# A change to a kernel

A Trainium2 kernel in raw Bass for eight cores. Each change is traced through the code before it is run; then its result is given, and at the end why.

## The inputs

From the reference program:

~~~python
kernel_name = 'mk_recurrent_d1_jaxref_1024_9f5075'
def setup_inputs(seed: int = 0):
    np.random.seed(seed)
    _w = jnp.asarray
    def _L0_attn_setup():
        import jax, jax.numpy as jnp
        import numpy as np
        DECAY_MIN = 0.9
        DECAY_MAX = 0.999
        def _reference_tuple_inner(x, Wq, Wk, Wv, Wo, bo, Wg, bg, decay_param):
            B, L, D = x.shape
            M = Wq.shape[1]
            decay = DECAY_MIN + jax.nn.sigmoid(decay_param) * (DECAY_MAX - DECAY_MIN)
            q = x @ Wq
            k = x @ Wk
            v = x @ Wv
            gates = jax.nn.sigmoid(x @ Wg + bg)[..., 0]
            S0 = jnp.zeros((B, M, M), x.dtype)
            def scan_fn(S, inp):
                q_t, k_t, v_t, g_t = inp
                gk = k_t * g_t[:, None]
                gv = v_t * g_t[:, None]
                S = decay * S + gk[:, :, None] * gv[:, None, :]
                out_t = jnp.einsum('bd,bde->be', q_t, S)
                return (S, out_t)
            S_final, outs = jax.lax.scan(scan_fn, S0, (q.transpose(1, 0, 2), k.transpose(1, 0, 2), v.transpose(1, 0, 2), gates.T))
            outs = outs.transpose(1, 0, 2)
            y = outs @ Wo + bo
            return (y, S_final)
        key = jax.random.key(seed)
        ks = jax.random.split(key, 6)
        B, L, D, M = (8, 4096, 1024, 64)
        s = 0.02
        return {'x': jax.random.normal(ks[0], (B, L, D), jnp.float32), 'Wq': jax.random.normal(ks[1], (D, M), jnp.float32) * s, 'Wk': jax.random.normal(ks[2], (D, M), jnp.float32) * s, 'Wv': jax.random.normal(ks[3], (D, M), jnp.float32) * s, 'Wo': jax.random.normal(ks[4], (M, D), jnp.float32) * s, 'bo': jnp.zeros((D,), jnp.float32), 'Wg': jax.random.normal(ks[5], (D, 1), jnp.float32) * s, 'bg': jnp.zeros((1,), jnp.float32), 'decay_param': jnp.full((1,), 0.5, jnp.float32)}
    _L0_attn_in = _L0_attn_setup()
    def _L0_ffn_setup():
        import jax, jax.numpy as jnp
        import numpy as np
        DIM = 1024
        HIDDEN = 3072
        SCALE = 1.0 / 127.0
        def _dequant(w_int, dtype):
            return w_int.astype(dtype) * jnp.asarray(SCALE, dtype)
        key = jax.random.key(seed)
        k_x, k_g, k_u, k_d = jax.random.split(key, 4)
        x = jax.random.normal(k_x, (4, 2048, DIM), dtype=jnp.float32)
        w_gate = jax.random.randint(k_g, (HIDDEN, DIM), -127, 128, dtype=jnp.int32)
        w_up = jax.random.randint(k_u, (HIDDEN, DIM), -127, 128, dtype=jnp.int32)
        w_down = jax.random.randint(k_d, (DIM, HIDDEN), -127, 128, dtype=jnp.int32)
        return {'x': x, 'w_gate': w_gate, 'w_up': w_up, 'w_down': w_down}
    _L0_ffn_in = _L0_ffn_setup()
    _d = {
        "L0_attn_x": _L0_attn_in["x"],
        "L0_attn_Wq": _L0_attn_in["Wq"],
        "L0_attn_Wk": _L0_attn_in["Wk"],
        "L0_attn_Wv": _L0_attn_in["Wv"],
        "L0_attn_Wo": _L0_attn_in["Wo"],
        "L0_attn_bo": _L0_attn_in["bo"],
        "L0_attn_Wg": _L0_attn_in["Wg"],
        "L0_attn_bg": _L0_attn_in["bg"],
        "L0_attn_decay_param": _L0_attn_in["decay_param"],
        "L0_ffn_w_gate": _L0_ffn_in["w_gate"],
        "L0_ffn_w_up": _L0_ffn_in["w_up"],
        "L0_ffn_w_down": _L0_ffn_in["w_down"],
    }
    _x0 = _d["L0_attn_x"]
    _d["L0_attn_x"] = jax.random.normal(jax.random.fold_in(jax.random.key(seed), 1), (4, 4096, 1024), dtype=_x0.dtype)
    del _x0
    return _d
~~~

## The kernel

This version passes the check below. Parts that the changes do not touch are left out, as marked.

~~~python
import numpy as np
import ml_dtypes
from contextlib import ExitStack
import concourse.bass as bass
import concourse.mybir as mybir
from concourse.bass_utils import run_bass_kernel_spmd
F32 = mybir.dt.float32
F16 = mybir.dt.float16
BF16 = mybir.dt.bfloat16
I32 = mybir.dt.int32
AF = mybir.ActivationFunctionType
OP = mybir.AluOpType
D = 1024
M = 64
H = 3072
N = 2048
NH = N // 2
NCH = N // 128
HCH = NCH // 2
NDC = D // 128
NHC = H // 128
WC = 194
NXS = 4
NGU = 5
NPAIR = NHC // 2
NCST = 64 + 192 + 4 + NCH + 2
QS = float(np.float32(1.0 / 127.0))
HS = 2.0 ** -7
EPS = 1e-5
DECAY_MIN, DECAY_MAX = 0.9, 0.999
SIDE = ("tr", "cw", "kvg", "qkT", "px", "S0", "score", "recur")
PLAIN = [(0, 0), (1, 0), (0, 1), (1, 1)]
DSEQ = [(0, 1), (0, 5), (0, 2), (0, 6), (1, 1), (0, 7), (0, 3), (0, 4), (1, 5), (1, 6), (1, 2), (1, 7), (1, 3), (1, 4)]
DSEQ += [(P, m) for P in range(2, 8) for m in (1, 5, 6, 2, 7, 3, 4)]
def down_stage(half, hooks, norms):
    out = []
    for k, (P, m) in enumerate(DSEQ[28 * half:28 * half + 28]):
        p = P % 4
        sums = lambda *which: [("SD", (P + 1, i)) for i in which] if p < 3 else []
        tail = lambda n: [("dres", (P, n)), ("dst", (P, n))]
        out.append(("dp", (P, m)))
        out += norms.get(k, [])
# ... lines 43 to 75 left out
def stage_order():
# ... lines 77 to 89 left out
    order += [("gate", 3), ("plain", 3), ("up", 3), ("h", 3), ("TS_1", 1), ("kvg", 5), ("kvg_ev", 5),
              ("wd_load", 0), ("wd_load", 1), ("decay_2", 0)]
    slots = [[] for _ in range(4 * NPAIR)]
    slots[4] = [("kvg", 6), ("kvg_ev", 6), ("cw", 0)]
    slots[5] = [("kvg", 7), ("kvg_ev", 7)]
    slots[8] = [("gates_0", 0)]
    slots[10] = [("gates_1", 0)]
    slots[12] = [("kvs_v", 0)]
    slots[16] = [("kvs_k", 0)]
    for i in range(16):
        slots[max(4, 3 + 2 * i)].append(("px_sq", i))
        slots[5 + 2 * i].append(("px", i))
        if i % 2 == 1 and i // 2 + 2 < 8:
            slots[5 + 2 * i].append(("px_load", i // 2 + 2))
    for c in range(HCH):
        slots[10 + 2 * c].append(("qkT", c))
    slots[36] += [("px_gates_0", 0)]
    slots[37] += [("px_gates_1", 0)]
    slots[40] += [("px_gates_2", 0)]
# ... lines 109 to 128 left out
    hooks = {0: [("recur", 4)], 1: [("score", 5), ("mask", 5)], 3: [("recur", 5)], 4: [("score", 6), ("mask", 6)],
             6: [("recur", 6), ("score", 7), ("mask", 7)], 8: [("recur", 7)]}
    hook = lambda k: hooks.setdefault(k, [])
    at = (7, 8, 9, 11, 12, 13, 15, 16)
    norms = {at[j] + 2: [("norm", 8 + j)] for j in range(1, 8)}
# ... lines 134 to 143 left out
    for i in range(4):
        hook(21 + i).append(("T_half", i))
    hook(26).extend([("S_half", 0), ("qkT", 8)])
    hook(27).extend([("S_half", 1), ("qkT", 9)])
    order += down_stage(0, hooks, norms)
    slots = [[] for _ in range(4 * NPAIR)]
    for c in range(2, HCH):
        slots[c].append(("qkT", 8 + c))
    slots[2].append(("gates_0", 1))
    slots[4].append(("gates_1", 1))
    slots[6].append(("kvs_v", 1))
    slots[7].append(("kvs_k", 1))
    for k in range(HCH):
        slots[12 + 3 * k] += [("score", 8 + k), ("mask", 8 + k)]
        slots[14 + 3 * k] += [("recur", 8 + k)]
# ... lines 159 to 168 left out
def build_nc():
    nc = bass.Bass("TRN2", target_bir_lowering=False)
    xpfm = nc.dram_tensor("xpfm", [8, 128, NDC * 256], F32, kind="ExternalInput").ap()
    xtm = nc.dram_tensor("xtm", [N, D], F32, kind="ExternalInput").ap()
    wall = nc.dram_tensor("wall", [128, NDC * WC], F32, kind="ExternalInput").ap()
    wob = nc.dram_tensor("wob", [M + 1, D], F32, kind="ExternalInput").ap()
    wgu = nc.dram_tensor("wgu", [NHC, 128, 2048], I32, kind="ExternalInput").ap()
    wdt = nc.dram_tensor("wdt", [NHC, 128, 1024], I32, kind="ExternalInput").ap()
    cst = nc.dram_tensor("cst", [128, NCST], F32, kind="ExternalInput").ap()
    out = nc.dram_tensor("out", [N, D], F32, kind="ExternalOutput").ap()
    order = stage_order()
    with ExitStack() as stack:
        E_ = stack.enter_context
        sb = lambda name, shape, dt: E_(nc.sbuf_tensor(name, shape, dt))
        xnT = sb("xnT", [128, NDC * NH], F16)
        wd = sb("wd", [128, NHC * 1024], F16)
        hT = sb("hT", [128, NHC * NH], F16)
        gu = [sb(f"gu{i}", [128, 2048], F16) for i in range(NGU)]
        xs = [sb(f"xs{i}", [128, D], F32) for i in range(NXS)]
        xnt_all = sb("xnt_all", [128, 2 * D], F16)
        xpsq_all = sb("xpsq_all", [128, 2 * D], BF16)
        S_w = [sb(f"S_w{i}", [128, 1024], F16) for i in range(4)]
        m5 = [sb(f"m5_{i}", [128, 512], F32) for i in range(2)]
        wa = sb("wa", [128, NDC * WC], BF16)
        wo = sb("wo", [M + 1, D], BF16)
        kv = sb("kv", [128, HCH * 128], BF16)
        kvs = sb("kvs", [128, HCH * 128], BF16)
        kvp = sb("kvp", [128, NCH * 128], BF16)
        qtk = sb("qtk", [128, HCH * 64], BF16)
        qkT = sb("qkT", [M, HCH * 256], BF16)
        outsa = sb("outsa", [M + 1, NH], BF16)
        pt = [sb(f"pt{i}", [128, 128], BF16) for i in range(2)]
        S_bf = [sb(f"S_bf{i}", [M, M], BF16) for i in range(2)]
        sg_all = sb("sg_all", [128, 3 * 512], F32)
        xr = [sb(f"xr{i}", [128, D], F32) for i in range(2)]
        con = sb("con", [128, NCST], F32)
        pw = sb("pw", [128, 4 + NCH], F32)
        cwn = sb("cwn", [128, 129], F32)
        bst = [sb(f"bst{i}", [128, 12], F32) for i in range(2)]
        mv = sb("mv", [128, 2 * NCH], F32)
        ve = sb("ve", [128, NCH], F32)
        rs = sb("rs", [128, NCH], F32)
# ... lines 211 to 214 left out
        t16 = [sb(f"t16_{i}", [128, NCH], F32) for i in range(6)]
        g8 = sb("g8", [128, NCH], F32)
        gw8 = sb("gw8", [128, NCH], F32)
        gd8 = sb("gd8", [128, NCH], F32)
        e8 = [sb(f"e8_{i}", [128, HCH], F32) for i in range(3)]
        econst = sb("econst", [128, 1], F32)
        mhalf = sb("mhalf", [128, 1], F32)
# ... lines 222 to 225 left out
        xpsq = [xpsq_all[:, D * i:D * i + D] for i in range(2)]
        SD_home = [xpsq_all[:].bitcast(F16), kvp[:].bitcast(F16)]
        T_w = [t[:].bitcast(F16) for t in xs]
        xp = [t[:].bitcast(BF16) for t in xr]
        sg = [sg_all[:, 512 * i:512 * i + 512] for i in range(3)]
        id16 = con[:, 0:64].bitcast(F16)
        idb, tril, mean_w = (con[:, 64 * i:64 * i + 64].bitcast(BF16) for i in range(1, 4))
        kbf = con[:, 64:256].bitcast(BF16)
        pexp = con[:, 256:260 + NCH]
        decb, bgb = con[:, 260 + NCH:261 + NCH], con[:, 261 + NCH:262 + NCH]
        bank = [E_(nc.psum_tensor(f"bank{i}", [128, 512], F32)) for i in range(8)]
        W_A, W_B, W_D = bank[4:6], bank[0:2], bank[2:4]
        sem = lambda name: E_(nc.semaphore(name))
# ... lines 239 to 292 left out
        dve_kvp = sem("dve_kvp")
        dve_S0 = sem("dve_S0")
        dve_mask = sem("dve_mask")
        dve_state = sem("dve_state")
# ... lines 297 to 304 left out
        dve_dadd = sem("dve_dadd")
        pool_dec = sem("pool_dec")
        pool_pw = sem("pool_pw")
        pool_rs = sem("pool_rs")
        pool_nb = sem("pool_nb")
        pool_e = sem("pool_e")
        pool_prs = sem("pool_prs")
        pool_pe = sem("pool_pe")
        pool_res = sem("pool_res")
        def x_tile(i):
            if 4 <= i < 8:
                return wd[:, (i + 4) * 2048:(i + 5) * 2048].bitcast(F32)
            return xs[i % NXS][:]
        def x_landed(i):
            return (ld_x[i], 16) if i < 8 else (ld_x[i % NXS], 16 * (i // NXS))
        def xnT_by_act(i):
            return i in (1, 6) or i >= 8
        def xnT_done(i):
            if xnT_by_act(i):
                return act_xnT, sum(xnT_by_act(j) for j in range(i + 1))
            return dve_xnT, sum(not xnT_by_act(j) for j in range(i + 1))
        def read_out(stage, i):
            if stage == "tr":
                return xnT_done(i)
            sem_of = {"cw": dve_cw, "kvg": dve_kvg, "qkT": act_qkT, "px": dve_px, "S0": dve_S0,
                      "score": dve_mask, "recur": dve_state}
            return sem_of[stage], i + 1
        side_bank, side_free, at = {}, {}, [None, None]
# ... lines 333 to 339 left out
        def gu_loads(idx):
            return 16 * (idx // NGU + 1)
        def hcols(hc, n0, n):
            return slice(hc * NH + n0, hc * NH + n0 + n)
        DGROUP = ((0, 0), (1, 1), (0, 1), (1, 0))
        def dprod(P, m):
            return DSEQ.index((P, m)) + 1
# ... lines 347 to 362 left out
        def TD_copy(i, d):
            return bass.AP(hT, 2 * d * NH + (i - 2) * 256, [[NHC * NH, 128], [NH, 2], [1, 256]])
        def TD_copied(P, i):
            return (i == 2 and P in (2, 3)) or (i in (3, 4) and P == 3)
        def wd_cols(hc, dh, n):
            if n == 1:
                return wd[:, hc * 1024 + dh * 512:hc * 1024 + dh * 512 + 512]
            return bass.AP(wd, hc * 1024 + dh * 512, [[NHC * 1024, 128], [1024, n], [1, 512]])
        def td_done(half, i):
            return ((6, 9, 12, 15), (6, 21, 24, 27))[half][i - 1]
        def sd_done(P, i):
            return 18 * (P // 4) + 4 * (P % 4) + 2 + i
        def SD_chunks(i, d, n):
            if i < 3:
                return SD_home[i - 1][:, d * 128:(d + n) * 128]
            return S_w[(2 if i == 3 else 0) + d // 8][:, d % 8 * 128:(d % 8 + n) * 128]
        def res_added(f):
            return (pool_res, f + 1) if f < 16 else (dve_res, f - 15)
        D_A, D_B, D_D = bank[4:6], bank[0], bank[2]
        D_WO = [bank[1], bank[3], bank[1], bank[3]]
        block = stack.enter_context(nc.Block())
        @block.tensor
        def _(pe):
            def gate(k):
                hc, nh = PLAIN[k]
                if nh == 0:
                    pe.wait_ge(ld_gate[hc % NGU], gu_loads(hc))
                if hc == 0:
                    pe.wait_ge(*xnT_done((1, 6)[nh]))
                    pe.wait_ge(*xnT_done(nh * 4 + 3))
                if k >= 3:
                    pe.wait_ge(act_silu, k - 2)
                    pe.wait_ge(dve_h, k - 2)
                for dc in range(NDC):
                    mm = pe.matmul(out=bank[2 * (k % 3)][:], lhsT=gu[hc % NGU][:, dc * 128:(dc + 1) * 128],
                                   rhs=xnT[:, dc * NH + nh * 512:dc * NH + nh * 512 + 512],
                                   start=(dc == 0), stop=(dc == NDC - 1))
                mm.then_inc(pe_gate, 1)
            def up(k):
                hc, nh = PLAIN[k]
                if nh == 0:
                    pe.wait_ge(ld_up[hc % NGU], gu_loads(hc))
                for dc in range(NDC):
                    mm = pe.matmul(out=bank[2 * (k % 3) + 1][:],
                                   lhsT=gu[hc % NGU][:, 1024 + dc * 128:1024 + (dc + 1) * 128],
                                   rhs=xnT[:, dc * NH + nh * 512:dc * NH + nh * 512 + 512],
                                   start=(dc == 0), stop=(dc == NDC - 1))
                mm.then_inc(pe_up, 1)
            def product(out, weight, moving, start):
                for d in range(4):
                    mm = pe.matmul(out=out[:], lhsT=weight(d), rhs=moving(d), start=(start and d == 0),
                                   stop=(d == 3), skip_group_check=True)
                return mm
            def win(k):
# ... lines 417 to 419 left out
                A = lambda m, r, c: lambda d: buf[r - 1][:, m * 1024 + (4 * c - 4 + d) * 128:
                                                         m * 1024 + (4 * c - 3 + d) * 128]
                B = lambda r, c: lambda d: xnT[:, (4 * r - 4 + d) * NH + (c - 1) * 512:
                                               (4 * r - 4 + d) * NH + c * 512]
                S = lambda i, m: lambda d: S_w[i - 1][:, m * 512 + d * 128:m * 512 + (d + 1) * 128]
                T = lambda i: lambda d: T_w[i - 1][:, d * 512:(d + 1) * 512]
                if q == 0:
# ... lines 427 to 429 left out
                    else:
                        pe.wait_ge(act_silu, 4 * g)
                    product(W_A[0], A(0, 1, 1), B(1, 1), True).then_inc(pe_m1, 1)
                    product(W_D[0], S(1, 0), T(1), True).then_inc(pe_m5, 1)
                    if g == NPAIR:
                        pe.wait_ge(act_final, 16)
                        pe.wait_ge(dve_sg, 16)
                    else:
                        pe.wait_ge(dve_h, 4 * g)
                    product(W_A[1], A(1, 1, 1), B(1, 1), True).then_inc(pe_m1, 1)
                    product(W_D[1], S(1, 1), T(1), True).then_inc(pe_m5, 1)
                elif q == 1:
                    pe.wait_ge(dve_S, 4 * w + 2)
                    pe.wait_ge(act_seed, 4 * w + 1)
                    product(W_A[0], S(2, 0), T(2), False).then_inc(pe_m6, 1)
                    product(W_B[0], A(0, 1, 2), B(2, 1), False).then_inc(pe_m2, 1)
                    pe.wait_ge(act_seed, 4 * w + 3)
                    product(W_A[1], S(2, 1), T(2), False).then_inc(pe_m6, 1)
                    product(W_B[1], A(1, 1, 2), B(2, 1), False).then_inc(pe_m2, 1)
                elif q == 2:
                    if first:
                        pe.wait_ge(dve_S, 4 * w + 4)
                    pe.wait_ge(dve_add, 4 * w + 1)
                    product(W_A[0], S(3, 0), T(3), False).then_inc(pe_m7, 1)
                    product(W_D[0], S(4, 0), B(2, 2), False).then_inc(pe_m3, 1)
                    pe.wait_ge(dve_add, 4 * w + 2)
                    product(W_A[1], S(3, 1), T(3), False).then_inc(pe_m7, 1)
                else:
                    if first:
                        pe.wait_ge(dve_T, 4 * half + 4)
                    pe.wait_ge(dve_add, 4 * w + 3)
                    product(W_A[0], A(0, 2, 2), T(4), False).then_inc(pe_m4, 1)
                    product(W_D[1], S(4, 1), B(2, 2), False).then_inc(pe_m3, 1)
                    pe.wait_ge(dve_add, 4 * w + 4)
                    product(W_A[1], A(1, 2, 2), T(4), False).then_inc(pe_m4, 1)
            def dproduct(out, h, w, start, d0=0, d1=12):
                for d in range(d0, d1):
                    mm = pe.matmul(out=out[:], lhsT=h(d), rhs=w(d), start=(start and d == 0),
                                   stop=(d == 11), skip_group_check=True)
                return mm
            def wo_product(P, n):
                r, dh = DGROUP[n]
                f, c = 4 * P + n, 2 * P + r
                if f == 0:
                    pe.wait_ge(ld_wo, 16)
                if f >= 2:
                    pe.wait_ge(dve_sg, f - 1)
                pe.wait_ge(dve_state, c + 1)
                pe.matmul(out=D_WO[n][:], lhsT=outsa[:, c % 8 * 128:(c % 8 + 1) * 128],
                          rhs=wo[:, dh * 512:(dh + 1) * 512], start=True, stop=True).then_inc(pe_wo, 1)
            def dp(P, m):
                half, p = P // 4, P % 4
                hblk = lambda r, c: lambda d: hT[:, hcols(12 * (c - 1) + d, (2 * p + r - 1) * 128, 128)]
                wblk = lambda r: lambda d: wd_cols(12 * (r - 1) + d, r - 1, 1)
                B21 = lambda d: wd_cols(12 + d, 0, 1)
                sums = lambda i: lambda d: SD_chunks(i, d, 1)
                tsum = lambda i: lambda d: TD_copy(i, d) if TD_copied(P, i) else TD_home(half, i, d, 1)
                A = D_A[p % 2]
                if m == 1:
# ... lines 489 to 492 left out
                    if P == 0:
                        pe.wait_ge(ld_wd[0], 16 * 12)
                        pe.wait_ge(ld_wd[1], 16 * 12)
                    mm = dproduct(A, hblk(1, 1), wblk(1), True)
                elif m == 5:
                    if p == 0:
# ... lines 499 to 502 left out
                    pe.wait_ge(dve_SD, sd_done(P, 1))
                    mm = dproduct(D_D, sums(1), tsum(1), True)
                elif m == 6:
                    pe.wait_ge(act_dseed, 2 * P + 1)
# ... lines 507 to 510 left out
                    pe.wait_ge(dve_SD, sd_done(P, 2))
                    mm = dproduct(A, sums(2), tsum(2), False)
                elif m == 2:
                    pe.wait_ge(act_dseed, 2 * P + 1)
                    mm = dproduct(D_B, hblk(1, 2), B21, False)
                elif m == 7:
                    pe.wait_ge(dve_dadd, 2 * P + 1)
# ... lines 518 to 521 left out
                    pe.wait_ge(dve_SD, sd_done(P, 3))
                    mm = dproduct(A, sums(3), tsum(3), False)
                elif m == 3:
                    pe.wait_ge(dve_SD, sd_done(P, 4))
                    mm = dproduct(D_D, sums(4), wblk(2), False)
                else:
                    pe.wait_ge(dve_dadd, 2 * P + 2)
                    if p == 0:
                        pe.wait_ge(dve_TD, td_done(half, 4))
                    elif P == 3:
                        pe.wait_ge(ld_tc[2], 16 * 3)
                    dproduct(A, hblk(2, 2), tsum(4), False, 0, 6)
                    wo_product(P, 3)
                    mm = dproduct(A, hblk(2, 2), tsum(4), False, 6, 12)
                mm.then_inc(pe_dprod, 1)
            pe.wait_ge(ld_const, 16)
            for stage, i in order:
                ps = side_bank.get((stage, i))
                if (stage, i) in side_free:
                    pe.wait_ge(*side_free[stage, i])
                if stage == "warm":
                    for n in range(i):
                        pe.matmul(out=bank[7][:, 0:384], lhsT=idb, rhs=kbf, start=True, stop=True)
                elif stage == "tr":
                    if 4 <= i < 8:
                        pe.wait_ge(*xnT_done(i - 2))
                    pe.wait_ge(act_norm, i + 1)
                    for dc in range(NDC):
                        mm = pe.transpose(out=ps.bitcast(F16)[:, dc * 128:(dc + 1) * 128],
                                          in_=xnt[i % 2][:, dc * 128:(dc + 1) * 128],
                                          identity=id16)
                    mm.then_inc(pe_tr, 1)
                elif stage == "cw":
                    for dc in range(NDC):
                        mm = pe.matmul(out=ps[:, 0:129], lhsT=mean_w,
                                       rhs=wa[:, dc * WC:dc * WC + 129],
                                       start=(dc == 0), stop=(dc == NDC - 1))
                    mm.then_inc(pe_cw, 1)
                elif stage == "kvg":
                    if i == 0:
                        pe.wait_ge(ld_wa, 16)
                    pe.wait_ge(*xnT_done(i))
                    for dc in range(NDC):
                        c0 = dc * NH + (i % 8) * 128
                        mm = pe.matmul(out=ps[:, 0:WC], lhsT=xnT[:, c0:c0 + 128],
                                       rhs=wa[:, dc * WC:(dc + 1) * WC],
                                       start=(dc == 0), stop=(dc == NDC - 1))
                    mm.then_inc(pe_kvg, 1)
                elif stage == "qkT":
                    c = i % 8
                    pe.wait_ge(dve_kvg, i + 1)
                    pe.transpose(out=ps.bitcast(BF16)[0:M, 0:128], in_=qtk[:, c * 64:(c + 1) * 64],
                                 identity=idb)
                    pe.transpose(out=ps.bitcast(BF16)[0:M, 128:256],
                                 in_=kv[:, c * 128:c * 128 + 64],
                                 identity=idb).then_inc(pe_qkT, 1)
                elif stage == "px":
                    t, c0 = i // 2, i % 2 * 1024
                    if i % 2 == 0:
                        pe.wait_ge(ld_xp[t % 2], 16 * (t // 2 + 1))
                    for dc in range(NDC):
                        pe.matmul(out=ps[:, 0:130], lhsT=xp[t % 2][:, c0 + dc * 128:c0 + (dc + 1) * 128],
                                  rhs=wa[:, dc * WC:dc * WC + 130],
                                  start=(dc == 0), stop=(dc == NDC - 1))
                    pe.wait_ge(act_pxsq, i + 1)
                    for dc in range(NDC):
                        mm = pe.matmul(out=ps[:, 130:131], lhsT=xpsq[i % 2][:, dc * 128:(dc + 1) * 128],
                                       rhs=wa[:, 129:130],
                                       start=(dc == 0), stop=(dc == NDC - 1))
                    mm.then_inc(pe_px, 1)
                elif stage == "S0":
                    pe.wait_ge(dve_kvp, 2)
                    for cc in range(NCH):
                        mm = pe.matmul(out=ps[0:M, 0:M], lhsT=kvp[:, cc * 128:cc * 128 + 64],
                                       rhs=kvp[:, cc * 128 + 64:(cc + 1) * 128],
                                       start=(cc == 0), stop=(cc == NCH - 1))
                    mm.then_inc(pe_S0, 1)
                elif stage == "score":
                    c = i % 8
                    pe.wait_ge(act_qkT, i + 1)
                    pe.matmul(out=ps[:, 0:128], lhsT=qkT[:, c * 256 + 128:(c + 1) * 256],
                              rhs=qkT[:, c * 256:c * 256 + 128],
                              start=True, stop=True).then_inc(pe_score, 1)
                elif stage == "recur":
                    c = i % 8
                    pe.wait_ge(dve_mask, i + 1)
                    if c == 0:
                        pe.wait_ge(dve_kvs, i // 8 + 1)
                    if i == 0:
                        pe.wait_ge(dve_S0, 1)
                    else:
                        pe.wait_ge(dve_state, i)
                    v_c = kvs[:, c * 128 + 64:(c + 1) * 128]
                    pe.matmul(out=ps[0:M, 0:128], lhsT=v_c, rhs=pt[i % 2][:], start=True, stop=False)
                    pe.matmul(out=ps[0:M, 0:128], lhsT=S_bf[i % 2][:],
                              rhs=qkT[:, c * 256:c * 256 + 128], start=False, stop=True)
                    pe.matmul(out=ps[0:M, 128:192], lhsT=kvs[:, c * 128:c * 128 + 64], rhs=v_c,
                              start=True, stop=True).then_inc(pe_recur, 1)
                elif stage == "gate":
                    gate(i)
                elif stage == "up":
                    up(i)
                elif stage == "win":
                    win(i)
                elif stage == "dp":
                    dp(*i)
# ... lines 628 to 630 left out
        def _(v):
            def B_blk(r, c):
                return bass.AP(xnT, (4 * r - 4) * NH + (c - 1) * 512, [[NDC * NH, 128], [NH, 4], [1, 512]])
            def A_blk(g, r, c):
                return bass.AP(gu[(2 * g + r - 1) % NGU], (4 * c - 4) * 128,
                               [[2048, 128], [1024, 2], [1, 512]])
            def wait_weights(g, r):
                idx = 2 * g + r - 1
                v.wait_ge(ld_gate[idx % NGU], gu_loads(idx))
                v.wait_ge(ld_up[idx % NGU], gu_loads(idx))
            def S1(g):
                wait_weights(g, 1)
                wait_weights(g, 2)
                v.tensor_tensor(out=S_w[0][:], in0=A_blk(g, 2, 1), in1=A_blk(g, 2, 2),
                                op=OP.add).then_inc(dve_S, 1)
            def S2(g):
                v.wait_ge(dve_S, 4 * (g - 1) + 1)
                v.tensor_tensor(out=S_w[1][:], in0=S_w[0][:], in1=A_blk(g, 1, 1),
                                op=OP.subtract).then_inc(dve_S, 1)
            def S3(g):
                v.tensor_tensor(out=S_w[2][:], in0=A_blk(g, 1, 1), in1=A_blk(g, 2, 1),
                                op=OP.subtract).then_inc(dve_S, 1)
            def S4(g):
                v.wait_ge(dve_S, 4 * (g - 1) + 2)
                v.tensor_tensor(out=S_w[3][:], in0=A_blk(g, 1, 2), in1=S_w[1][:],
                                op=OP.subtract).then_inc(dve_S, 1)
            def h_of(g, r, c, up, silu):
                v.scalar_tensor_tensor(out=hT[:, hcols((2 * g + r - 1) % NHC, (c - 1) * 512, 512)],
                                       in0=up, scalar=QS * HS, in1=silu, op0=OP.mult,
                                       op1=OP.mult).then_inc(dve_h, 1)
            def h_blk(P, r, c, d, n):
                return bass.AP(hT, (12 * (c - 1) + d) * NH + (2 * (P % 4) + r - 1) * 128,
                               [[NHC * NH, 128], [NH, n], [1, 128]])
            def SD_1(P, d, n):
                v.tensor_tensor(out=SD_chunks(1, d, n), in0=h_blk(P, 2, 1, d, n), in1=h_blk(P, 2, 2, d, n),
                                op=OP.add).then_inc(dve_SD, 1)
            def SD_2(P, d, n):
                v.tensor_tensor(out=SD_chunks(2, d, n), in0=SD_chunks(1, d, n), in1=h_blk(P, 1, 1, d, n),
                                op=OP.subtract).then_inc(dve_SD, 1)
            def SD_3(P):
                for d, n in ((0, 8), (8, 4)):
                    op = v.tensor_tensor(out=SD_chunks(3, d, n), in0=h_blk(P, 1, 1, d, n), in1=h_blk(P, 2, 1, d, n),
                                         op=OP.subtract)
                op.then_inc(dve_SD, 1)
            def SD_4(P):
                v.wait_ge(dve_SD, sd_done(P, 2))
                for d, n in ((0, 8), (8, 4)):
                    op = v.tensor_tensor(out=SD_chunks(4, d, n), in0=h_blk(P, 1, 2, d, n), in1=SD_chunks(2, d, n),
                                         op=OP.subtract)
                op.then_inc(dve_SD, 1)
# ... lines 681 to 729 left out
            def add_C12(P):
                v.wait_ge(act_dseed, 2 * P + 2)
                v.wait_ge(pe_dprod, dprod(P, 6))
                v.tensor_tensor(out=D_D[:], in0=D_A[P % 2][:], in1=m5[P % 2][:], op=OP.add).then_inc(dve_dadd, 1)
            def add_C22(P):
                v.wait_ge(pe_dprod, dprod(P, 7))
                v.tensor_tensor(out=m5[P % 2][:], in0=D_A[P % 2][:], in1=m5[P % 2][:],
                                op=OP.add).then_inc(dve_dadd, 1)
            def dfin(P, n):
                r, dh = DGROUP[n]
                f, chunk, cols = 4 * P + n, 2 * P + r, slice(dh * 512, (dh + 1) * 512)
                v.wait_ge(act_final, f + 1)
                v.wait_ge(pe_wo, f + 1)
                v.tensor_tensor(out=sg[f % 3], in0=sg[f % 3], in1=D_WO[n][:], op=OP.mult).then_inc(dve_sg, 1)
                if P >= 4:
                    v.wait_ge(ld_res[r], 16 * (chunk // 2 + 1))
                    v.wait_ge(dve_sg, f + 1)
                    v.tensor_tensor(out=xr[r][:, cols], in0=sg[f % 3], in1=xr[r][:, cols],
                                    op=OP.add).then_inc(dve_res, 1)
            def T_sum(half, i):
                out, in0, in1 = ((T_w[0], B_blk(1, 2), B_blk(1, 1)), (T_w[1], B_blk(2, 2), T_w[0]),
                                 (T_w[2], B_blk(2, 2), B_blk(1, 2)), (T_w[3], B_blk(2, 1), T_w[1]))[i]
                if i in (1, 3):
                    v.wait_ge(dve_T, 4 * half + (1 if i == 1 else 2))
                v.tensor_tensor(out=out, in0=in0, in1=in1, op=OP.subtract).then_inc(dve_T, 1)
# ... lines 755 to 757 left out
            for stage, i in order:
                ps = side_bank.get((stage, i))
                if stage == "stats":
                    v.wait_ge(*x_landed(i))
# ... lines 762 to 769 left out
                elif stage == "ev" and not xnT_by_act(i):
                    v.wait_ge(pe_tr, i + 1)
                    v.tensor_copy(out=bass.AP(xnT, (i % 8) * 128, [[NDC * NH, 128], [NH, NDC], [1, 128]]),
                                  in_=side_bank["tr", i].bitcast(F16)[:]).then_inc(dve_xnT, 1)
                elif stage == "decay_1":
# ... lines 775 to 782 left out
                                    op1=OP.add).then_inc(dve_dcy, 1)
                elif stage == "cw":
                    v.wait_ge(pe_cw, 1)
                    v.tensor_copy(out=cwn[:], in_=ps[:, 0:129]).then_inc(dve_cw, 1)
                elif stage == "kvg_ev":
                    c, ps = i % 8, side_bank["kvg", i]
                    if i == 0:
                        v.wait_ge(pool_pw, 1)
                    v.wait_ge(pe_kvg, i + 1)
                    v.tensor_copy(out=kv[:, c * 128:(c + 1) * 128], in_=ps[:, 0:128])
                    v.tensor_copy(out=zo[:, i:i + 1], in_=ps[:, 128:129])
                    v.tensor_scalar(out=qtk[:, c * 64:(c + 1) * 64], in0=ps[:, 130:194],
                                    scalar1=pw[:, 0:1], scalar2=None,
                                    op0=OP.mult).then_inc(dve_kvg, 1)
                elif stage == "gates_0":
                    v.wait_ge(dve_kvg, 8 * (i + 1))
                    v.wait_ge(ld_const, 16)
                    v.tensor_scalar(out=e8[0][:], in0=zo[:, 8 * i:8 * i + 8], scalar1=bgb,
                                    scalar2=None, op0=OP.add).then_inc(dve_zn, 1)
                elif stage == "gates_1":
                    hs = slice(8 * i, 8 * i + 8)
                    v.wait_ge(pool_e, i + 1)
                    v.tensor_scalar(out=e8[2][:], in0=e8[1][:], scalar1=1.0, scalar2=None,
                                    op0=OP.add).then_inc(dve_gate, 1)
                    v.wait_ge(dve_gate, 3 * i + 1)
                    v.reciprocal(out=g8[:, hs], in_=e8[2][:]).then_inc(dve_gate, 1)
                    v.wait_ge(dve_gate, 3 * i + 2)
                    v.tensor_scalar(out=gw8[:, hs], in0=g8[:, hs], scalar1=pw[:, 1:2], scalar2=None,
                                    op0=OP.mult)
                    v.tensor_scalar(out=gd8[:, hs], in0=g8[:, hs], scalar1=pw[:, 2:3], scalar2=None,
                                    op0=OP.mult).then_inc(dve_gate, 1)
                elif stage in ("kvs_v", "kvs_k"):
                    half_of = lambda t, c0: bass.AP(t, c0, [[HCH * 128, 128], [128, HCH], [1, 64]])
                    per_token = lambda t: bass.AP(t, 8 * i, [[NCH, 128], [1, HCH], [0, 64]])
                    if stage == "kvs_v":
                        v.wait_ge(dve_gate, 3 * i + 3)
                        v.tensor_tensor(out=half_of(kvs, 64), in0=half_of(kv, 64), in1=per_token(g8),
                                        op=OP.mult)
                    else:
                        v.tensor_tensor(out=half_of(kvs, 0), in0=half_of(kv, 0), in1=per_token(gw8),
                                        op=OP.mult).then_inc(dve_kvs, 1)
                elif stage == "px":
                    v.wait_ge(pe_px, i + 1)
                    if i == 0:
                        v.wait_ge(dve_cw, 1)
                    v.tensor_copy(out=su[:, 2 * i:2 * i + 2], in_=ps[:, 129:131]).then_inc(dve_su, 1)
                    v.wait_ge(dve_su, i + 1)
                    v.scalar_tensor_tensor(out=kvp[:, i * 128:(i + 1) * 128], in0=cwn[:, 0:128],
                                           scalar=su[:, 2 * i:2 * i + 1], in1=ps[:, 0:128],
                                           op0=OP.mult, op1=OP.add)
                    v.scalar_tensor_tensor(out=zp[:, i:i + 1], in0=cwn[:, 128:129],
                                           scalar=su[:, 2 * i:2 * i + 1], in1=ps[:, 128:129],
                                           op0=OP.mult, op1=OP.add).then_inc(dve_px, 1)
                elif stage == "px_gates_0":
                    sums = bass.AP(su, 0, [[2 * NCH, 128], [2, NCH]])
                    squares = bass.AP(su, 1, [[2 * NCH, 128], [2, NCH]])
                    v.wait_ge(dve_px, NCH)
                    v.tensor_scalar(out=t16[0][:], in0=sums, scalar1=1.0 / D, scalar2=None,
# ... lines 841 to 872 left out
                                    op=OP.mult).then_inc(dve_pstep, 1)
                elif stage == "px_scale":
                    v.wait_ge(dve_pstep, 9)
                    v_half = bass.AP(kvp, 1024 * i + 64, [[NCH * 128, 128], [128, 8], [1, 64]])
                    v.tensor_tensor(out=v_half, in0=v_half,
                                    in1=bass.AP(t16[5], 8 * i, [[NCH, 128], [1, 8], [0, 64]]),
                                    op=OP.mult).then_inc(dve_kvp, 1)
                elif stage == "S0":
                    v.wait_ge(pe_S0, 1)
                    v.tensor_copy(out=S_bf[0][:], in_=ps[0:M, 0:M]).then_inc(dve_S0, 1)
                elif stage == "mask":
                    v.wait_ge(pe_score, i + 1)
                    v.scalar_tensor_tensor(out=pt[i % 2][:], in0=side_bank["score", i][:, 0:128],
                                           scalar=gd8[:, i:i + 1], in1=tril,
                                           op0=OP.mult, op1=OP.mult).then_inc(dve_mask, 1)
                elif stage == "recur":
                    v.wait_ge(pe_recur, i + 1)
                    c = i % 8
                    if i >= 8:
                        v.wait_ge(pe_wo, i - 7)
                    v.tensor_copy(out=outsa[0:M, c * 128:(c + 1) * 128], in_=ps[0:M, 0:128])
                    v.scalar_tensor_tensor(out=S_bf[1 - i % 2][:], in0=S_bf[i % 2][:],
                                           scalar=pw[0:M, 3:4], in1=ps[0:M, 128:192],
                                           op0=OP.mult, op1=OP.add).then_inc(dve_state, 1)
                elif stage == "h":
                    hc, nh = PLAIN[i]
                    v.wait_ge(act_silu, i + 1)
                    v.wait_ge(pe_up, i + 1)
                    v.scalar_tensor_tensor(out=hT[:, hcols(hc, nh * 512, 512)],
                                           in0=bank[2 * (i % 3) + 1][:], scalar=QS * HS,
                                           in1=sg[i % 2], op0=OP.mult,
# ... lines 904 to 997 left out
        def _(s):
            def dsilu(P, n):
                f = 4 * P + n
                if n == 1:
                    s.wait_ge(dve_dadd, 2 * P + 2)
                else:
                    s.wait_ge(pe_dprod, dprod(P, (2, 0, 3, 4)[n]))
                if f >= 3:
                    s.wait_ge(*res_added(f - 3))
                s.activation(out=sg[f % 3], in_=(D_B, m5[P % 2], D_D, D_A[P % 2])[n][:], func=AF.Silu,
                             scale=QS / HS).then_inc(act_final, 1)
# ... lines 1009 to 1011 left out
            for stage, i in order:
                ps = side_bank.get((stage, i))
                if stage == "norm":
                    s.wait_ge(pool_nb, i + 1)
# ... lines 1016 to 1019 left out
                elif stage == "ev" and xnT_by_act(i):
                    s.wait_ge(pe_tr, i + 1)
                    if i == 8:
                        s.wait_ge(pe_dprod, dprod(1, 6))
                        s.wait_ge(ld_tc[0], 16)
                    s.activation(out=bass.AP(xnT, (i % 8) * 128, [[NDC * NH, 128], [NH, NDC], [1, 128]]),
                                 in_=side_bank["tr", i].bitcast(F16)[:], func=AF.Copy).then_inc(act_xnT, 1)
                elif stage == "qkT":
                    c = i % 8
                    s.wait_ge(pe_qkT, i + 1)
                    s.activation(out=qkT[:, c * 256:(c + 1) * 256], in_=ps.bitcast(BF16)[0:M, 0:256],
                                 func=AF.Copy).then_inc(act_qkT, 1)
                elif stage == "px_sq":
                    t = i // 2
                    if i % 2 == 0:
                        s.wait_ge(ld_xp[t % 2], 16 * (t // 2 + 1))
                    if i >= 2:
                        s.wait_ge(pe_px, i - 1)
                    s.activation(out=xpsq[i % 2], in_=xp[t % 2][:, i % 2 * 1024:i % 2 * 1024 + 1024],
                                 func=AF.Square).then_inc(act_pxsq, 1)
# ... lines 1040 to 1088 left out
                elif stage == "tcopy_act":
                    s.wait_ge(pe_dprod, dprod(0, 4))
                    s.dma_start(out=bass.AP(hT, 0, [[NHC * NH, 128], [NH, 24], [1, 256]]),
                                in_=TD_home(0, 2, 0, 12)).then_inc(ld_tc[0], 16)
        @block.gpsimd
        def _(g):
            def load_gate(idx):
                g.dma_start(out=gu[idx % NGU][:, 0:1024],
                            in_=wgu[idx % NHC][:, 0:1024]).then_inc(ld_gate[idx % NGU], 16)
            def load_up(idx):
                g.dma_start(out=gu[idx % NGU][:, 1024:2048],
                            in_=wgu[idx % NHC][:, 1024:2048]).then_inc(ld_up[idx % NGU], 16)
            for stage, i in order:
# ... lines 1102 to 1112 left out
                    g.tensor_tensor(out=dtmp[0][:], in0=econst[:], in1=decb,
                                    op=OP.pow).then_inc(pool_dec, 1)
                elif stage == "decay_1":
                    g.wait_ge(dve_dcy, 3)
                    g.tensor_tensor(out=pw[:, 0:4], in0=bass.AP(dcy, 0, [[1, 128], [0, 4]]),
                                    in1=pexp[:, 0:4], op=OP.pow).then_inc(pool_pw, 1)
                elif stage == "decay_2":
                    g.tensor_tensor(out=pw[:, 4:4 + NCH], in0=bass.AP(dcy, 0, [[1, 128], [0, NCH]]),
                                    in1=pexp[:, 4:4 + NCH], op=OP.pow).then_inc(pool_pw, 1)
                elif stage == "stats":
                    g.wait_ge(dve_ve, i + 1)
                    g.tensor_tensor(out=rs[:, i:i + 1], in0=ve[:, i:i + 1], in1=mhalf[:],
                                    op=OP.pow).then_inc(pool_rs, 1)
                    g.wait_ge(pool_rs, i + 1)
                    g.tensor_scalar(out=nb[:, i:i + 1], in0=mv[:, 2 * i:2 * i + 1], scalar1=rs[:, i:i + 1],
                                    scalar2=-1.0, op0=OP.mult, op1=OP.mult).then_inc(pool_nb, 1)
                elif stage == "gates_0":
                    g.wait_ge(dve_zn, i + 1)
                    g.tensor_tensor(out=e8[1][:], in0=bass.AP(econst, 0, [[1, 128], [0, HCH]]),
                                    in1=e8[0][:], op=OP.pow).then_inc(pool_e, 1)
                elif stage == "px_gates_0":
                    g.wait_ge(dve_pve, 1)
                    g.tensor_tensor(out=t16[2][:], in0=t16[1][:],
                                    in1=bass.AP(mhalf, 0, [[1, 128], [0, NCH]]),
                                    op=OP.pow).then_inc(pool_prs, 1)
                elif stage == "px_gates_1":
                    g.wait_ge(dve_pzn, 1)
                    g.tensor_tensor(out=t16[4][:], in0=bass.AP(econst, 0, [[1, 128], [0, NCH]]),
                                    in1=t16[0][:], op=OP.pow).then_inc(pool_pe, 1)
                elif stage == "px_load":
# ... lines 1143 to 1185 left out
        def _(y):
            for stage, i in order:
# ... lines 1188 to 1206 left out
                elif stage == "tcopy":
                    y.wait_ge(pe_dprod, dprod(i, 4))
                    homes = {1: [(0, 4), (4, 4), (8, 1), (9, 1), (10, 1), (11, 1)], 2: [(0, 4), (4, 4), (8, 4)]}[i]
                    for d, n in homes:
                        y.dma_start(out=bass.AP(hT, 2 * d * NH + i * 256, [[NHC * NH, 128], [NH, 2 * n], [1, 256]]),
                                    in_=TD_home(0, i + 2, d, n)).then_inc(ld_tc[i], 16)
            y.wait_ge(st_out[0], 32 * 8)
            y.wait_ge(st_out[1], 32 * 8)
    return nc
_CACHE = {}
def _get_nc():
    if "nc" not in _CACHE:
        nc = build_nc()
        nc.finalize()
        _CACHE["nc"] = nc
    return _CACHE["nc"]
# ... lines 1223 to 1266 left out
    for core in range(8):
# ... lines 1268 to 1290 left out
    for core in range(8):
# ... lines 1292 to 1295 left out
~~~

## The check

Each version is built for the chip and then run in the instruction-level simulator with its race detector on. The run must end, and the outputs must be finite and agree with the reference within bounds. A version can fail by a data race, a semaphore race, a deadlock, NaN or inf, wrong values, a read of memory that it has not written, or a refusal by the build. The simulator fills memory that was never written with NaN and refuses most reads of bytes that still belong to an earlier tile.

## Change 1, to the kernel above

~~~diff
--- before.py
+++ after.py
@@ -96,6 +96,7 @@
     slots[10] = [("gates_1", 0)]
     slots[12] = [("kvs_v", 0)]
     slots[16] = [("kvs_k", 0)]
+    slots[18] = [("zeros", 0)]
     for i in range(16):
         slots[max(4, 3 + 2 * i)].append(("px_sq", i))
         slots[5 + 2 * i].append(("px", i))
@@ -191,14 +192,13 @@
         m5 = [sb(f"m5_{i}", [128, 512], F32) for i in range(2)]
         wa = sb("wa", [128, NDC * WC], BF16)
         wo = sb("wo", [M + 1, D], BF16)
-        kv = sb("kv", [128, HCH * 128], BF16)
-        kvs = sb("kvs", [128, HCH * 128], BF16)
+        qkv = sb("qkv", [128, HCH * 192], BF16)
+        kvs = sb("kvs", [128, HCH * 128 + 64], BF16)
         kvp = sb("kvp", [128, NCH * 128], BF16)
-        qtk = sb("qtk", [128, HCH * 64], BF16)
-        qkT = sb("qkT", [M, HCH * 256], BF16)
+        qkT = sb("qkT", [128, HCH * 256], BF16)
         outsa = sb("outsa", [M + 1, NH], BF16)
         pt = [sb(f"pt{i}", [128, 128], BF16) for i in range(2)]
-        S_bf = [sb(f"S_bf{i}", [M, M], BF16) for i in range(2)]
+        S_bf = [sb(f"S_bf{i}", [128, 128], BF16) for i in range(2)]
         sg_all = sb("sg_all", [128, 3 * 512], F32)
         xr = [sb(f"xr{i}", [128, D], F32) for i in range(2)]
         con = sb("con", [128, NCST], F32)
@@ -311,6 +311,7 @@
         pool_prs = sem("pool_prs")
         pool_pe = sem("pool_pe")
         pool_res = sem("pool_res")
+        pool_zero = sem("pool_zero")
         def x_tile(i):
             if 4 <= i < 8:
                 return wd[:, (i + 4) * 2048:(i + 5) * 2048].bitcast(F32)
@@ -570,10 +571,9 @@
                 elif stage == "qkT":
                     c = i % 8
                     pe.wait_ge(dve_kvg, i + 1)
-                    pe.transpose(out=ps.bitcast(BF16)[0:M, 0:128], in_=qtk[:, c * 64:(c + 1) * 64],
-                                 identity=idb)
-                    pe.transpose(out=ps.bitcast(BF16)[0:M, 128:256],
-                                 in_=kv[:, c * 128:c * 128 + 64],
+                    pe.transpose(out=ps.bitcast(BF16)[:, 0:128],
+                                 in_=qkv[:, c * 192:c * 192 + 128], identity=idb)
+                    pe.transpose(out=ps.bitcast(BF16)[:, 128:256], in_=qkv[:, c * 192 + 64:(c + 1) * 192],
                                  identity=idb).then_inc(pe_qkT, 1)
                 elif stage == "px":
                     t, c0 = i // 2, i % 2 * 1024
@@ -592,12 +592,14 @@
                 elif stage == "S0":
                     pe.wait_ge(dve_kvp, 2)
                     for cc in range(NCH):
-                        mm = pe.matmul(out=ps[0:M, 0:M], lhsT=kvp[:, cc * 128:cc * 128 + 64],
+                        mm = pe.matmul(out=ps[:, 0:M], lhsT=kvp[:, cc * 128:(cc + 1) * 128],
                                        rhs=kvp[:, cc * 128 + 64:(cc + 1) * 128],
                                        start=(cc == 0), stop=(cc == NCH - 1))
                     mm.then_inc(pe_S0, 1)
                 elif stage == "score":
                     c = i % 8
+                    if i == 0:
+                        pe.wait_ge(pool_zero, 4)
                     pe.wait_ge(act_qkT, i + 1)
                     pe.matmul(out=ps[:, 0:128], lhsT=qkT[:, c * 256 + 128:(c + 1) * 256],
                               rhs=qkT[:, c * 256:c * 256 + 128],
@@ -611,11 +613,12 @@
                         pe.wait_ge(dve_S0, 1)
                     else:
                         pe.wait_ge(dve_state, i)
-                    v_c = kvs[:, c * 128 + 64:(c + 1) * 128]
-                    pe.matmul(out=ps[0:M, 0:128], lhsT=v_c, rhs=pt[i % 2][:], start=True, stop=False)
-                    pe.matmul(out=ps[0:M, 0:128], lhsT=S_bf[i % 2][:],
+                    pe.matmul(out=ps[:, 0:128], lhsT=kvs[:, c * 128 + 64:(c + 1) * 128 + 64], rhs=pt[i % 2][:],
+                              start=True, stop=False)
+                    pe.matmul(out=ps[:, 0:128], lhsT=S_bf[i % 2][:],
                               rhs=qkT[:, c * 256:c * 256 + 128], start=False, stop=True)
-                    pe.matmul(out=ps[0:M, 128:192], lhsT=kvs[:, c * 128:c * 128 + 64], rhs=v_c,
+                    pe.matmul(out=ps[:, 128:192], lhsT=kvs[:, c * 128:(c + 1) * 128],
+                              rhs=kvs[:, c * 128 + 64:(c + 1) * 128],
                               start=True, stop=True).then_inc(pe_recur, 1)
                 elif stage == "gate":
                     gate(i)
@@ -789,9 +792,9 @@
                     if i == 0:
                         v.wait_ge(pool_pw, 1)
                     v.wait_ge(pe_kvg, i + 1)
-                    v.tensor_copy(out=kv[:, c * 128:(c + 1) * 128], in_=ps[:, 0:128])
+                    v.tensor_copy(out=qkv[:, c * 192 + 64:(c + 1) * 192], in_=ps[:, 0:128])
                     v.tensor_copy(out=zo[:, i:i + 1], in_=ps[:, 128:129])
-                    v.tensor_scalar(out=qtk[:, c * 64:(c + 1) * 64], in0=ps[:, 130:194],
+                    v.tensor_scalar(out=qkv[:, c * 192:c * 192 + 64], in0=ps[:, 130:194],
                                     scalar1=pw[:, 0:1], scalar2=None,
                                     op0=OP.mult).then_inc(dve_kvg, 1)
                 elif stage == "gates_0":
@@ -812,14 +815,15 @@
                     v.tensor_scalar(out=gd8[:, hs], in0=g8[:, hs], scalar1=pw[:, 2:3], scalar2=None,
                                     op0=OP.mult).then_inc(dve_gate, 1)
                 elif stage in ("kvs_v", "kvs_k"):
-                    half_of = lambda t, c0: bass.AP(t, c0, [[HCH * 128, 128], [128, HCH], [1, 64]])
+                    to_s = lambda c0: bass.AP(kvs, c0, [[HCH * 128 + 64, 128], [128, HCH], [1, 64]])
+                    of_qkv = lambda c0: bass.AP(qkv, c0, [[HCH * 192, 128], [192, HCH], [1, 64]])
                     per_token = lambda t: bass.AP(t, 8 * i, [[NCH, 128], [1, HCH], [0, 64]])
                     if stage == "kvs_v":
                         v.wait_ge(dve_gate, 3 * i + 3)
-                        v.tensor_tensor(out=half_of(kvs, 64), in0=half_of(kv, 64), in1=per_token(g8),
+                        v.tensor_tensor(out=to_s(64), in0=of_qkv(128), in1=per_token(g8),
                                         op=OP.mult)
                     else:
-                        v.tensor_tensor(out=half_of(kvs, 0), in0=half_of(kv, 0), in1=per_token(gw8),
+                        v.tensor_tensor(out=to_s(0), in0=of_qkv(64), in1=per_token(gw8),
                                         op=OP.mult).then_inc(dve_kvs, 1)
                 elif stage == "px":
                     v.wait_ge(pe_px, i + 1)
@@ -879,7 +883,8 @@
                                     op=OP.mult).then_inc(dve_kvp, 1)
                 elif stage == "S0":
                     v.wait_ge(pe_S0, 1)
-                    v.tensor_copy(out=S_bf[0][:], in_=ps[0:M, 0:M]).then_inc(dve_S0, 1)
+                    v.wait_ge(pool_zero, 4)
+                    v.tensor_copy(out=S_bf[0][0:M, 0:M], in_=ps[0:M, 0:M]).then_inc(dve_S0, 1)
                 elif stage == "mask":
                     v.wait_ge(pe_score, i + 1)
                     v.scalar_tensor_tensor(out=pt[i % 2][:], in0=side_bank["score", i][:, 0:128],
@@ -891,7 +896,7 @@
                     if i >= 8:
                         v.wait_ge(pe_wo, i - 7)
                     v.tensor_copy(out=outsa[0:M, c * 128:(c + 1) * 128], in_=ps[0:M, 0:128])
-                    v.scalar_tensor_tensor(out=S_bf[1 - i % 2][:], in0=S_bf[i % 2][:],
+                    v.scalar_tensor_tensor(out=S_bf[1 - i % 2][0:M, 0:M], in0=S_bf[i % 2][0:M, 0:M],
                                            scalar=pw[0:M, 3:4], in1=ps[0:M, 128:192],
                                            op0=OP.mult, op1=OP.add).then_inc(dve_state, 1)
                 elif stage == "h":
@@ -1027,7 +1032,7 @@
                 elif stage == "qkT":
                     c = i % 8
                     s.wait_ge(pe_qkT, i + 1)
-                    s.activation(out=qkT[:, c * 256:(c + 1) * 256], in_=ps.bitcast(BF16)[0:M, 0:256],
+                    s.activation(out=qkT[0:M, c * 256:(c + 1) * 256], in_=ps.bitcast(BF16)[0:M, 0:256],
                                  func=AF.Copy).then_inc(act_qkT, 1)
                 elif stage == "px_sq":
                     t = i // 2
@@ -1119,6 +1124,12 @@
                 elif stage == "decay_2":
                     g.tensor_tensor(out=pw[:, 4:4 + NCH], in0=bass.AP(dcy, 0, [[1, 128], [0, NCH]]),
                                     in1=pexp[:, 4:4 + NCH], op=OP.pow).then_inc(pool_pw, 1)
+                elif stage == "zeros":
+                    g.memset(kvs[:, HCH * 128:HCH * 128 + 64], 0.0).then_inc(pool_zero, 1)
+                    for t in S_bf:
+                        g.memset(t[:], 0.0).then_inc(pool_zero, 1)
+                    g.wait_ge(pool_zero, 3)
+                    g.memset(qkT[M:128, :], 0.0).then_inc(pool_zero, 1)
                 elif stage == "stats":
                     g.wait_ge(dve_ve, i + 1)
                     g.tensor_tensor(out=rs[:, i:i + 1], in0=ve[:, i:i + 1], in1=mhalf[:],
~~~

### Trace

1. The hunks, in order.
- `slots[18] = [("zeros", 0)]`: a new stage in the first `slots` list.
- Buffers: `kv` and `qtk` merge into `qkv` [128, 1536]; `kvs` gains 64 columns; `qkT` becomes [128, 2048]; `S_bf` becomes [128, 128]; all bf16.
- New semaphore `pool_zero`.
- PE `qkT`: two 128×128 transposes from `qkv` into `ps[:, 0:256]`.
- PE `S0`: 128-column `lhsT`, output `ps[:, 0:M]`; `score` 0 waits on `pool_zero` 4.
- PE `recur`: three matmuls on 128 partitions.
- DVE `kvg_ev`, `kvs_v`, `kvs_k`: re-addressed to `qkv` and the wider `kvs`.
- DVE `S0` waits on `pool_zero` 4; `S_bf` is accessed as `[0:M, 0:M]`.
- ACT `qkT` writes `qkT[0:M, ...]`.
- GpSimd `zeros`: four memsets.

2. Does the `zeros` stage reach `order` intact? The assignment to `slots[18]` stands before both loops that append. `px_sq` at 3+2i and `px` at 5+2i use odd slots (or 4). `qkT` at 10+2c puts c=4 into slot 18 by `append`, so the slot holds `zeros`, then `("qkT", 4)`. Lines 109 to 128 are left out. PE looks the stage up with `side_bank.get` and `in side_free`, and `zeros` is not in `SIDE`, so it takes no bank.

3. SBUF growth in bytes per partition. `kv` 2048 + `qtk` 1024 = 3072 against `qkv` 3072. `kvs` goes from 2048 to 2176. `qkT` keeps 4096, since only the partition count changes. Each `S_bf` goes from 128 to 256. Growth is 128 + 256 = 384.
The visible total before the change: xnT 16384, wd 49152, hT 49152, gu 20480, xs 16384, xnt_all 4096, xpsq_all 4096, S_w 8192, m5 4096 give 172032. wa 3104, wo 2048, kv 2048, kvs 2048, kvp 4096, qtk 1024, qkT 4096, outsa 2048, pt 512, S_bf 256 add 21280, giving 193312. sg_all 6144, xr 8192, con 1112, pw 80, cwn 516, bst 96, mv 128, ve 64, rs 64, t16 384, g8/gw8/gd8 192, e8 96, 8 add 17076, giving 210388.
After the change this is 210772. The Trainium skill, SBUF — State Buffer, gives about 208 KiB usable, which leaves about 2,000. The small tensors of lines 211 to 214 (`zo`, `su`, `zp` and others) are left out, so the total cannot be closed exactly; the visible part fits.

4. Layout of `qkv`. Chunk c holds q at 192c..192c+63, k at +64..+127, v at +128..+191. `kvg_ev` copies `ps[:, 0:128]` (k then v) to `c*192+64:(c+1)*192` and scaled q to `c*192:c*192+64`. For c=0 these are 64:192 and 0:64; for c=7, 1408:1536 and 1344:1408, ending at the tensor's width. The two writes are disjoint. `of_qkv(128)` picks v, last element 128+1344+63 = 1535; `of_qkv(64)` picks k. `to_s` steps partitions by 1088, the new row length of `kvs`, and ends at 64+896+63 = 1023, short of the tail.

5. Transposes. The first reads q|k and yields qᵀ in partitions 0..63, kᵀ in 64..127; the second reads k|v and yields kᵀ in 0..63. ACT copies only `[0:M, 0:256]`, which is qᵀ then kᵀ, the old content. Both reads follow `pe.wait_ge(dve_kvg, i + 1)`, whose increment sits on the last instruction of `kvg_ev` i, after the k|v copy.
Does the merge open a write-after-read hole in the second half? `kvg_ev` 8+c rewrites chunk c, read earlier by the transposes of `qkT` c and by `kvs_*` 0. It waits on `pe_kvg` ≥ i+1, raised by a later PE matmul, and matmuls complete in program order. The v part, newly read by PE, is read in that same instruction stream.

6. PSUM width. Outputs now cover partitions 64..127 of the side bank. What `side_bank` holds is built in lines 333 to 339, left out. `score` already writes `ps[:, 0:128]` with a 128-column `lhsT`, and `kvg` writes `ps[:, 0:WC]`, so these banks have 128 partitions, and the `side_free` wait guards by stage, not by partition. The evacuating readers are unchanged.

7. Does `score` read unwritten rows? Both operands now span 128 partitions of `qkT`. Rows 64..127 come from `g.memset(qkT[M:128, :], 0.0)`, the fourth increment of `pool_zero`; `pe.wait_ge(pool_zero, 4)` at i=0 precedes all scores. The added terms are 0·0. Does the memset collide with ACT, which writes chunks 0..3 from slots 10 to 16? ACT writes partitions 0..63 and the memset 64..127, so the bytes are disjoint. No later instruction writes those rows.

8. Semaphore counts. The memsets bring `pool_zero` to 1, 2, 3, then `g.wait_ge(pool_zero, 3)`, then 4. Value 3 needs all three increments, since the fourth is behind the wait, and value 4 needs all four. No wait can be met by different sets. The memsets wait on no other engine. Earlier GpSimd stages such as `gates_0` wait on DVE work from slot 8, while DVE's `S0` needs `dve_kvp` 2, which comes after `px_gates_2` at slot 40. `score` 0 precedes `mask` 0, which needs `gd8` and `qkT` 0; its exact slot is left out.

9. `S0`. `lhsT` is k|v of `kvp` chunk cc, so rows 0..63 hold kᵀv and rows 64..127 hold vᵀv, unread. All of `kvp` is written by `px` 0..15 and `px_scale`, under `dve_kvp` 2. The copy into `S_bf[0][0:M, 0:M]` overlaps the memset and is ordered by `v.wait_ge(pool_zero, 4)`. The first write to `S_bf[1]`, in `recur` 0, comes later on DVE and after `pe_recur` 1.

10. `recur`, first matmul. `lhsT` is columns 128c+64..128c+191: v of chunk c, then k of chunk c+1. For c=0: 64:192; c=3: 448:576; c=7: 960:1088, where 1024:1088 is the zeroed tail. All eight k blocks come from one `kvs_k` instruction, awaited by `dve_kvs` ≥ i//8+1 at c=0. The tail is covered by PE's wait in `score` 0, which precedes `recur` 0 through `dve_mask`. Output rows 0..63 are vᵀ·pt as before.
Second matmul: `S_bf` is S padded with zeros, `rhs` is qᵀ over zeros, so rows 0..63 gain Sᵀqᵀ and rows 64..127 gain 0. It accumulates on the same partitions and columns that `start=True` wrote. The third matmul's `start=True` clears written-bits after that group has ended and leaves the data; its rows 0..63 are kᵀv. DVE reads only `[0:M]`, and the spare rows hold finite products.
`kvs_*` 1 rewrites all chunks; the wider reads of `recur` 0..6 stay inside that same region, that of `recur` 7 also takes in the zeroed tail, and all finish with `pe_recur` 8, which DVE awaited earlier in its own `recur` 7.

11. Legality. The memsets target SBUF only; the slice starts at partition 64; matmul operands are bf16 with K=128, M=128, N ≤ 128.

12. Weighing. No fault follows from the printed lines. The riskiest new access is PE's read of `qkT[64:128]`, the `kvs` tail and the padding of `S_bf`, closed by `pe.wait_ge(pool_zero, 4)` and `v.wait_ge(pool_zero, 4)`. The remaining doubt is the SBUF margin of about 2 KiB before the tensors left out. The forecast is a pass.

Verdict before the run: it passes the check (chance of passing: 82 in 100).

### Result

The version failed with a data race.

~~~text
RaceCondition: Serialization hazard (Pool instruction with Q7 core 0 writing SBUF partitions 64-79 then Pool instruction with Q7 core 4 writing SBUF partitions 64-79): the earlier instruction is Pool instruction #70 and engine Pool is only synchronized with Pool instructions through #69 when the current instruction issues; two Q7 cores both reading, or both writing, the same 16 SBUF partitions at the same time can corrupt data and hang the Pool engine (seen on trn2 hardware). Make the Pool engine wait for the earlier instruction's completion before it issues the current one.
Earlier instruction:
I-5733 :  PL Memset out=[dt.bfloat16@qkT_set+131072:[[2048, 64], [1, 2048]]] mode=Const constant=0  update:S[pool_zero]++1
Current instruction:
I-5786 :  PL TensorTensor out=[dt.float32@t16_2_set:[[16, 128], [1, 16]]] in=[dt.float32@t16_1_set:[[16, 128], [1, 16]], dt.float32@mhalf_set:[[1, 128], [0, 16]]] op=AluOpType.pow  update:S[pool_prs]++1
~~~

## Trying a fix

The message's earlier instruction, Pool #70, is `g.memset(qkT[M:128, :], 0.0)`: its pattern has 64 partitions and starts at 131072 = 64·2048 elements. Pool counts Q7 cores from an operand's start partition, so core 0 writes 64-79 there. The current instruction, `pow` in `px_gates_0`, writes `t16[2]` from partition 0, so core 4 writes 64-79. Change 1 added this offset memset. Its `g.wait_ge(pool_zero, 3)` covers only the instructions before it, through #69. `g.wait_ge(dve_pve, 1)` does not imply count 4, since DVE waits for that only at `S0`, after the `px_gates` stages. Pool must wait for the memset itself before its next compute instruction. A wait inside `zeros` covers every printed or left-out successor, whereas one in `px_gates_0` depends on the stage order. The printed Pool compute outputs otherwise start at partition 0.

~~~diff
--- before.py
+++ after.py
@@ -1131,4 +1131,5 @@
                     g.wait_ge(pool_zero, 3)
                     g.memset(qkT[M:128, :], 0.0).then_inc(pool_zero, 1)
+                    g.wait_ge(pool_zero, 4)
                 elif stage == "stats":
                     g.wait_ge(dve_ve, i + 1)
~~~

Count 4 is reached only when all four memsets have completed, so the next Pool instruction cannot overlap the one that starts at partition 64. The wait depends on nothing but earlier Pool work, so it adds no cycle, and no further increment of `pool_zero` exists. No buffer or semaphore is added. The remaining risk is a second fault behind this one, in the widened PE reads or in the SBUF total; the build already completed, so the latter is closed. Chance of passing: 90 in 100.

The patched version passed the check.

The run confirms that `g.wait_ge(pool_zero, 4)` after the last memset suffices in the simulator; the patched version was not run on a chip. The patch cures the fault and gives up any overlap of that memset with later Pool work. A wait at the head of `px_gates_0` is another place. "DVE waits for that only at `S0`" holds for DVE's own waits, but `mask` 0 also inherits count 4 from PE's `score` 0, whose slot is left out. That `g.wait_ge(dve_pve, 1)` does not carry the count is therefore settled by the message, not by the printed lines.

## Why change 1 failed

The deciding rule is in the message: two cores must not both read or both write the same 16 partitions at once, even in different tensors. The Trainium skill, GPSIMD Engine Reference, agrees that consecutive Pool instructions are no barrier between cores. Before the change every printed Pool compute instruction spans partitions 0..127, so among those the mapping never shifts; the Pool lines left out cannot be checked. The message reports corruption and hangs on trn2.

The trace in hindsight. No step looked at the Pool instruction that follows the last memset. Step 8 quoted "then `g.wait_ge(pool_zero, 3)`, then 4" and treated that wait as a counting matter only. It never asked why Pool waits on itself before a write that shares no bytes with the three earlier memsets. That wait fences the 64-partition memset on one side; the stage ended with no matching wait on the other, and the patched version adds it.

Step 7 tested the memset against ACT and PE only ("the bytes are disjoint"). Step 11 closed it with "the slice starts at partition 64". Neither asked for order between Pool instructions on different tensors.

Step 12's "No fault follows from the printed lines" was written without working out which core touches which 16 partitions in the printed Pool instructions. The byte sums of step 3 recount correctly.

To carry over. When a change adds a GpSimd compute instruction whose operands start at another partition than those of its neighbours, work out which core touches which 16 partitions, both against the instructions before it and against those after it. Where two different cores both read or both write the same 16, the later instruction must be ordered after the completion of the earlier one, on other tensors too. Neighbours that start at the same partition do not meet this hazard. A self-wait on one side only can point to a missing one on the other.
